# Raw five-engine pipeline for the three-layer CIN interaction: rotated x0 copies, products split between VectorE and GpSimd, PSUM-resident xk, per-engine loops with computed semaphore counts

A Trainium2 kernel in raw Bass, reviewed for correctness before it was run.

## The reference

~~~python
import numpy as np
import jax
import jax.numpy as jnp
def _softmax(x, axis=-1):
    return jax.nn.softmax(x, axis=axis)
def _gelu(x):
    return jax.nn.gelu(x, approximate=True)
def _silu(x):
    return jax.nn.silu(x)
def _sigmoid(x):
    return jax.nn.sigmoid(x)
def _layernorm(x, axis=-1, eps=1e-05):
    m = jnp.mean(x, axis=axis, keepdims=True)
    v = jnp.var(x, axis=axis, keepdims=True)
    return (x - m) / jnp.sqrt(v + eps)
def _scatter_add(tgt, idx, src, axis=0):
    return tgt.at[idx].add(src)
def _segment_sum(src, seg, n):
    return jax.ops.segment_sum(src, seg, n)
kernel_name = 'mk_rec_standalone_d1_rec_r8_3f2cf4'
def setup_inputs(seed: int=0):
    np.random.seed(seed)
    _w = jnp.asarray
    def _rec_inputs():
        import jax
        import jax.numpy as jnp
        _rk = jax.random.key(seed)
        r_embeddings = 7.22013e-05 + 1.00017 * jax.random.normal(jax.random.fold_in(_rk, 1), (2048, 32, 16), jnp.float32)
        return r_embeddings
    r_embeddings = _rec_inputs()
    def _L0_rec_setup():
        import jax, jax.numpy as jnp
        import numpy as np
        B, M, D = (2048, 32, 16)
        LAYERS = [64, 64, 64]
        key = jax.random.key(seed)
        ks = jax.random.split(key, 4)
        inp = {'embeddings': jax.random.normal(ks[0], (B, M, D), dtype=jnp.float32)}
        hk_1 = M
        for i, hk in enumerate(LAYERS):
            scale = (2.0 / (M * hk_1 + hk)) ** 0.5
            inp[f'W{i}'] = jax.random.normal(ks[i + 1], (M, hk_1, hk), dtype=jnp.float32) * scale
            hk_1 = hk
        return inp
    _L0_rec_all = _L0_rec_setup()
    _L0_rec_in = {k: v for k, v in _L0_rec_all.items() if k in ('W0', 'W1', 'W2')}
    del _L0_rec_all
    return {'r_embeddings': r_embeddings, 'L0_rec_W0': _L0_rec_in['W0'], 'L0_rec_W1': _L0_rec_in['W1'], 'L0_rec_W2': _L0_rec_in['W2']}
def reference(r_embeddings, L0_rec_W0, L0_rec_W1, L0_rec_W2):
    import jax
    import jax.numpy as jnp
    def _L0_rec_ref(embeddings, W0, W1, W2):
        import jax, jax.numpy as jnp
        import numpy as np
        B, M, D = (2048, 32, 16)
        LAYERS = [64, 64, 64]
        x0 = embeddings
        xk = x0
        outs = []
        for W in (W0, W1, W2):
            xk = jax.nn.relu(jnp.einsum('bmd,bhd,mhk->bkd', x0, xk, W))
            outs.append(jnp.sum(xk, axis=2))
        return jnp.concatenate(outs, axis=1)
    y = _L0_rec_ref(r_embeddings, L0_rec_W0, L0_rec_W1, L0_rec_W2)
    return y
_drawn_inputs = setup_inputs
def setup_inputs(seed=0):
    import zlib
    import numpy as np
    out = dict(_drawn_inputs(seed))
    spreads = {}
    factors = {}
    for name, (base, spread) in spreads.items():
        noise = np.random.default_rng([zlib.crc32(name.encode()), seed]).standard_normal(out[name].shape)
        drawn = base * np.exp(spread * noise) if base else spread * noise
        out[name] = jnp.asarray(drawn.astype(out[name].dtype))
    for name, factor in factors.items():
        out[name] = (out[name] * factor).astype(out[name].dtype)
    return out
~~~

## The kernel

A first version; none has passed the check yet.

The kernel computes three layers of relu(sum over m,h of x0[m]·xk[h]·W[m,h,k]) and sums each layer over d. Rotated copies of x0 sit in SBUF, so 32 rotations times 32 partitions cover every (m,h) pair. VectorE multiplies them by xk held in PSUM, GpSimd takes part of the second half from an SBUF copy, and TensorE contracts the products with matching rotated weights. Layer 0 folds the symmetric pairs into 17 rotations. Six stages per period interleave two column pairs across layers, with all ordering expressed as closed-form semaphore counts over a peeled first period, five trips of three periods and a final stage.

~~~python
from contextlib import ExitStack
import concourse.bass as bass
from concourse import mybir
B, M, D, K = 2048, 32, 16, 64
Q = 4
BLK = 512
PAIRW = 2 * BLK
NPAIR = B * D // PAIRW
BB = BLK // D
A = M // Q
A0 = 5
NPERIOD = NPAIR // 2
PER_TRIP = 3
TRIPS = (NPERIOD - 1) // PER_TRIP
NX = 3
NZV, NZP = 3, 4
CH = 2
POOL_CH = 3
VEC_CH = 5
STAGES = [(0, 0), (2, -1), (0, 1), (1, 0), (1, 1), (2, 0)]
VEC_START = [0, 3, 8, 11, 16, 21]
VEC_ALL = 26
VEC_CHUNKS = [(0, 0), (0, 2), (0, 4), (1, 6), (0, 6)]
VEC_CHUNKS0 = [(0, 0), (0, 2), (0, 4)]
PE_ORDER = [("v", 0), ("g", 0), ("v", 1), ("v", 2), ("g", 1), ("v", 3), ("v", 4), ("g", 2)]
PE_ORDER0 = [("v", 0), ("v", 1), ("v", 2)]
class When:
    def __init__(self, tc, u=None):
        self.tc, self.u = tc, u
    def n(self, per_period, const):
        v = per_period * self.tc + const
        return v if self.u is None else self.u * (per_period * PER_TRIP) + v
    def back(self, periods):
        return When(self.tc - periods, self.u)
def set_ord(t, k):
    return (3, k // 2) if k % 2 == 0 else (3, k // 2 - 1)
def user_before(w, k):
    return (k - 2, 0) if k >= 2 and not (w.tc == 0 and k == 3) else (k + 4, 1)
def big_ord(k):
    return {1: -1, 3: 0, 4: 1, 5: 2}[k]
def vec_ord(tc, k):
    if tc == NPERIOD:
        return -VEC_CH
    return VEC_START[k] - (0 if tc == 0 and k == 0 else 5)
def vec_made(w, k, chunks):
    return w.n(VEC_ALL, vec_ord(w.tc, k) + chunks)
def pool_made(w, k, chunks=POOL_CH):
    return w.n(4 * POOL_CH, POOL_CH * big_ord(k) + chunks)
def landed(w, times):
    return 32 * times if w.u is None else w.u * 64 + 32 * times
def chunks_of(k):
    return VEC_CHUNKS if STAGES[k][0] else VEC_CHUNKS0
def half0_chunks(k):
    return 1 + max(i for i, (s, _) in enumerate(chunks_of(k)) if s == 0)
def half1_chunks(k):
    return 1 + max(i for i, (s, _) in enumerate(chunks_of(k)) if s == 1)
def build(nc, xt, w0, w0t, w1, w2, out):
    f32 = mybir.dt.float32
    ALU = mybir.AluOpType
    ACT = mybir.ActivationFunctionType
    AX = mybir.AxisListType
    N = NPAIR * PAIRW
    ctx = ExitStack()
    with ctx:
        def sb(name, shape):
            return ctx.enter_context(nc.sbuf_tensor(name, shape, f32))
        def ps(name, shape):
            return ctx.enter_context(nc.psum_tensor(name, shape, f32))
        def sem(name):
            return ctx.enter_context(nc.semaphore(name))
        twice = nc.dram_tensor("x0_twice", (2 * M, N), f32).ap()
        x0rot = sb("x0rot", [128, NX, A, PAIRW])
        x0rep = sb("x0rep", [128, 2, PAIRW])
        zv = sb("zv", [128, NZV, CH, PAIRW])
        zp = sb("zp", [128, NZP, CH, PAIRW])
        act_sb = sb("act_sb", [128, 2, BLK])
        half1 = sb("half1", [128, 2, PAIRW])
        w0_sb = sb("w0_sb", [128, A0, K])
        w0t_sb = sb("w0t_sb", [128, A0, K])
        w_sb = {1: sb("w1_sb", [128, A, 2, K]), 2: sb("w2_sb", [128, A, 2, K])}
        sums = sb("sums", [128, 3, NPAIR * BB])
        ident = sb("ident", [128, 128])
        xk0 = [ps(f"xk0_{i}", [128, PAIRW]) for i in range(2)]
        xk1 = ps("xk1", [128, PAIRW])
        acc = [ps(f"acc{i}", [128, BLK]) for i in range(2)]
        ident0 = sem("ident0")
        ident_made = sem("ident_made")
        w0_zeroed = sem("w0_zeroed")
        w0_landed = sem("w0_landed")
        w12_landed = {1: sem("w1_landed"), 2: sem("w2_landed")}
        w0_summed = sem("w0_summed")
        twice_made = [sem(f"twice_made{i}") for i in range(4)]
        x_landed = [[sem(f"x_landed{s}_{g}") for g in range(A // CH)] for s in range(NX)]
        rep_landed = [sem(f"rep_landed{i}") for i in range(2)]
        xk0_ready = [sem(f"xk0_ready{i}") for i in range(2)]
        xk1_ready = sem("xk1_ready")
        gates_passed = sem("gates_passed")
        half1_ready = sem("half1_ready")
        zv_ready, zv_used = sem("zv_ready"), sem("zv_used")
        zp_ready, zp_used = sem("zp_ready"), sem("zp_used")
        act_ready = [sem(f"act_ready{i}") for i in range(2)]
        act_summed = [sem(f"act_summed{i}") for i in range(2)]
        out_turned, out_copied, out_stored = sem("out_turned"), sem("out_copied"), sem("out_stored")
        def turned(g):
            bank = [xk0[0], xk0[1], xk1][(g // 2) % 3]
            return bank[:, BLK * (g % 2):BLK * (g % 2) + 3 * 128]
        block = ctx.enter_context(nc.Block())
        @block.sync
        def _(sp):
            cuts = [0, 2] + [2 + 10 * i for i in (1, 2, 3)]
            def make_twice(i):
                lo, hi = cuts[i] * PAIRW, cuts[i + 1] * PAIRW
                src = xt[:, lo:hi].unsqueeze(0).to_broadcast([2, M, hi - lo])
                dst = twice[:, lo:hi].rearrange("(two m) n -> two m n", two=2)
                sp.dma_start(dst, src).then_inc(twice_made[i], 16)
            def load_pair(p, slot, parity):
                cols = bass.ds(p * PAIRW, PAIRW)
                src = twice[0:M, cols].unsqueeze(0).to_broadcast([Q, M, PAIRW])
                sp.dma_start(x0rep[:, parity, :], src).then_inc(rep_landed[parity], 16)
                for a in range(A):
                    rows = [twice[Q * a + q:Q * a + q + M, cols] for q in range(Q)]
                    src = bass.AP(tensor=rows[0].tensor, offset=rows[0].offset, ap=[[N, Q], [N, M], [1, PAIRW]])
                    sp.dma_start(x0rot[:, slot, a, :], src).then_inc(x_landed[slot][a // CH], 16)
            make_twice(0)
            sp.wait_ge(w0_zeroed, 2)
            sp.dma_start(w0_sb[:, 0:4, :], w0[:, 0:4, :]).then_inc(w0_landed, 16)
            sp.dma_start(w0_sb[0:32, 4, :], w0[0:32, 4, :]).then_inc(w0_landed, 16)
            sp.dma_start(w0t_sb[32:128, 0, :], w0t[32:128, 0, :]).then_inc(w0_landed, 16)
            sp.dma_start(w0t_sb[:, 1:4, :], w0t[:, 1:4, :]).then_inc(w0_landed, 16)
            sp.wait_ge(twice_made[0], 16)
            load_pair(0, 0, 0)
            load_pair(1, 1, 1)
            sp.dma_start(w_sb[1][:], w1).then_inc(w12_landed[1], 16)
            sp.dma_start(w_sb[2][:], w2).then_inc(w12_landed[2], 16)
            make_twice(1)
            sp.wait_ge(twice_made[1], 16)
            sp.wait_ge(xk0_ready[0], 1)
            load_pair(2, 2, 0)
            make_twice(2)
            make_twice(3)
            sp.wait_ge(twice_made[2], 16)
            def next_pair(p, u=None):
                k, t = (5, (p - 3) // 2) if (p - 3) % 2 == 0 else (1, (p - 2) // 2)
                copied = When((p - 2) // 2, u).n(3, (p - 2) % 2 + 1)
                read_vec, read_pool = vec_made(When(t, u), k, VEC_CH), pool_made(When(t, u), k)
                sp.wait_ge(xk0_ready[0], copied)
                sp.sem_inc(gates_passed, 1)
                sp.wait_ge(zv_ready, read_vec)
                sp.sem_inc(gates_passed, 1)
                sp.wait_ge(zp_ready, read_pool)
                sp.sem_inc(gates_passed, 1)
                sp.wait_ge(twice_made[3], 16)
                load_pair(p if u is None else u * 6 + p, p % NX, p % 2)
            next_pair(3)
            with sp.Fori(0, 4) as u:
                for i in range(6):
                    next_pair(4 + i, u)
            for p in range(28, NPAIR):
                next_pair(p)
        @block.gpsimd
        def _(pool):
            nc.gpsimd.memset(w0_sb[:, 4, :], 0.0).then_inc(w0_zeroed, 1)
            nc.gpsimd.memset(w0t_sb[:], 0.0).then_inc(w0_zeroed, 1)
            nc.gpsimd.memset(ident[:], 0.0).then_inc(ident0, 1)
            pool.wait_ge(ident0, 1)
            nc.gpsimd.affine_select(out=ident[:], in_=ident[:], compare_op=ALU.not_equal, fill=1.0, base=0,
                                    pattern=[[-1, 128]], channel_multiplier=1).then_inc(ident_made, 1)
            def stage(w, k):
                layer, dp = STAGES[k]
                pc = 2 * w.tc + dp
                slot, times = pc % NX, pc // NX + 1
                o = big_ord(k)
                pool.wait_ge(half1_ready, w.n(4, o + 1))
                for c in range(POOL_CH):
                    if layer == 1:
                        pool.wait_ge(x_landed[slot][c], landed(w, times))
                    z = POOL_CH * (4 * w.tc + o) + c
                    if z >= NZP:
                        pool.wait_ge(zp_used, w.n(12, POOL_CH * o + c + 1 - NZP))
                    zi = z % NZP
                    i = nc.gpsimd.tensor_tensor(
                        zp[:, zi], x0rot[:, slot, CH * c:CH * c + CH, :],
                        half1[:, o % 2, :].unsqueeze(1).to_broadcast([128, CH, PAIRW]), ALU.mult)
                    i.then_inc(zp_ready, 1)
            def period(w):
                for k in (1, 3, 4, 5):
                    if not (w.tc == 0 and k == 1):
                        stage(w, k)
            period(When(0))
            with pool.Fori(0, TRIPS) as u:
                for j in range(PER_TRIP):
                    period(When(1 + j, u))
            stage(When(NPERIOD), 1)
        @block.vector
        def _(dve):
            dve.wait_ge(w0_landed, 64)
            nc.vector.tensor_tensor(w0_sb[:], w0_sb[:], w0t_sb[:], ALU.add).then_inc(w0_summed, 1)
            def sum_over_d(w, k):
                layer, dp = STAGES[k]
                per, c = set_ord(w, k)
                dve.wait_ge(act_ready[k % 2], w.n(per, c + 1))
                col = w.n(2 * BB, dp * BB)
                nc.vector.tensor_reduce(sums[:, layer, bass.ds(col, BB)],
                                        act_sb[:, k % 2, :].rearrange("p (b d) -> p b d", d=D),
                                        axis=AX.X, op=ALU.add).then_inc(act_summed[k % 2], 1)
            def stage(w, k):
                layer, dp = STAGES[k]
                pc = 2 * w.tc + dp
                slot, times = pc % NX, pc // NX + 1
                per, c0 = set_ord(w, k)
                zo = vec_ord(w.tc, k)
                chunks = VEC_CHUNKS if layer else VEC_CHUNKS0
                for c, (s, a) in enumerate(chunks):
                    if c == 0:
                        dve.wait_ge(xk0_ready[k % 2], w.n(per, c0 + 1))
                    if s == 1:
                        dve.wait_ge(xk1_ready, w.n(4, big_ord(k) + 1))
                    if layer < 2:
                        dve.wait_ge(x_landed[slot][a // CH], landed(w, times))
                    z = VEC_ALL * w.tc + zo + c
                    if z >= NZV:
                        dve.wait_ge(zv_used, w.n(VEC_ALL, zo + c + 1 - NZV))
                    na = CH if layer else min(CH, A0 - a)
                    xk = xk1 if s else xk0[k % 2]
                    i = nc.vector.tensor_tensor(
                        zv[:, z % NZV, 0:na], x0rot[:, slot, a:a + na, :],
                        xk[:, :].unsqueeze(1).to_broadcast([128, na, PAIRW]), ALU.mult)
                    i.then_inc(zv_ready, 1)
                    if c == 0:
                        if k >= 2 and not (w.tc == 0 and k == 3):
                            sum_over_d(w, k - 2)
                        elif k < 2 and w.tc > 0 and not (w.tc == NPERIOD):
                            sum_over_d(When(w.tc - 1, w.u), k + 4)
            def period(w):
                for k in range(6):
                    if not (w.tc == 0 and k == 1):
                        stage(w, k)
            period(When(0))
            with dve.Fori(0, TRIPS) as u:
                for j in range(PER_TRIP):
                    period(When(1 + j, u))
            sum_over_d(When(NPERIOD - 1), 4)
            stage(When(NPERIOD), 1)
            sum_over_d(When(NPERIOD - 1), 5)
            sum_over_d(When(NPERIOD), 1)
        @block.scalar
        def _(act):
            def relu(w, k):
                layer = STAGES[k][0]
                per, c = set_ord(w, k)
                if layer:
                    act.wait_ge(zp_used, pool_made(w, k))
                else:
                    act.wait_ge(zv_used, vec_made(w, k, len(VEC_CHUNKS0)))
                if w.u is not None or 3 * w.tc + c > 0:
                    act.wait_ge(act_summed[k % 2], w.n(per, c))
                readers = {2: 3, 4: 4, 5: 5, 0: 1}
                if k in readers and (k or w.tc):
                    kr = readers[k]
                    rper, rc = set_ord(w, kr)
                    act.wait_ge(half1_ready, w.n(4, big_ord(kr) + 1))
                    act.wait_ge(xk0_ready[kr % 2], w.n(rper, rc + 1))
                nc.scalar.activation(act_sb[:, k % 2, :], acc[k % 2][:, :], ACT.Relu).then_inc(act_ready[k % 2], 1)
            def source(k):
                return {3: (0, 0), 4: (2, 0), 5: (3, 0), 1: (4, 1)}[k]
            def wait_source(w, k):
                ks, back = source(k)
                per, c = set_ord(w, ks)
                act.wait_ge(act_ready[ks % 2], w.n(per, c + 1 - per * back))
                return ks % 2
            def fill(dst, parity, half):
                for blk in range(2):
                    row = K * blk + 32 * half
                    for q in range(Q):
                        last = nc.scalar.copy(dst[32 * q:32 * q + 32, BLK * blk:BLK * blk + BLK],
                                              act_sb[row:row + 32, parity, :])
                return last
            def fill_half1(w, k):
                parity = wait_source(w, k)
                o = big_ord(k)
                if w.u is not None or 4 * w.tc + o >= 2:
                    kb, back = {1: (4, 1), 3: (5, 1), 4: (1, 0), 5: (3, 0)}[k]
                    act.wait_ge(zp_ready, pool_made(w.back(back), kb))
                    act.wait_ge(xk1_ready, w.n(4, o - 1))
                fill(half1[:, o % 2, :], parity, 1).then_inc(half1_ready, 1)
            def fill_xk0(w, k):
                parity = wait_source(w, k)
                per, c = set_ord(w, k)
                if w.u is not None or 3 * w.tc + c > 0:
                    kb, back = user_before(w, k)
                    act.wait_ge(zv_ready, vec_made(w.back(back), kb, half0_chunks(kb)))
                fill(xk0[k % 2], parity, 0).then_inc(xk0_ready[k % 2], 1)
            def fill_xk1(w, k):
                o = big_ord(k)
                act.wait_ge(half1_ready, w.n(4, o + 1))
                if w.u is not None or 4 * w.tc + o > 0:
                    kb, back = {1: (5, 1), 3: (1, 0) if w.tc else (None, 0), 4: (3, 0), 5: (4, 0)}[k]
                    act.wait_ge(zv_ready, vec_made(w.back(back), kb, half1_chunks(kb)))
                for blk in range(2):
                    last = nc.scalar.copy(xk1[:, BLK * blk:BLK * blk + BLK],
                                          half1[:, o % 2, BLK * blk:BLK * blk + BLK])
                last.then_inc(xk1_ready, 1)
            def fill_x0(w, k):
                e = STAGES[k][1]
                per, c = set_ord(w, k)
                act.wait_ge(rep_landed[e], w.n(16, 16))
                if w.u is not None or 3 * w.tc + c > 0:
                    kb, back = user_before(w, k)
                    act.wait_ge(zv_ready, vec_made(w.back(back), kb, half0_chunks(kb)))
                for blk in range(2):
                    last = nc.scalar.copy(xk0[k % 2][:, BLK * blk:BLK * blk + BLK],
                                          x0rep[:, e, BLK * blk:BLK * blk + BLK])
                last.then_inc(xk0_ready[k % 2], 1)
            def period(w):
                first = w.tc == 0
                before = When(w.tc - 1, w.u)
                if not first:
                    fill_half1(w, 1)
                fill_x0(w, 0)
                if not first:
                    fill_xk0(w, 1)
                    relu(before, 5)
                    fill_xk1(w, 1)
                relu(w, 0)
                fill_x0(w, 2)
                fill_half1(w, 3)
                fill_xk0(w, 3)
                fill_xk1(w, 3)
                if not first:
                    relu(w, 1)
                relu(w, 2)
                fill_half1(w, 4)
                fill_xk0(w, 4)
                fill_xk1(w, 4)
                relu(w, 3)
                fill_half1(w, 5)
                fill_xk0(w, 5)
                fill_xk1(w, 5)
                relu(w, 4)
            period(When(0))
            with act.Fori(0, TRIPS) as u:
                for j in range(PER_TRIP):
                    period(When(1 + j, u))
            end = When(NPERIOD)
            fill_half1(end, 1)
            fill_xk0(end, 1)
            relu(When(NPERIOD - 1), 5)
            fill_xk1(end, 1)
            relu(end, 1)
            rows = zv[:, :, :, :].rearrange("p z a n -> p (z a n)")[:, 0:8 * 2 * 3 * K].rearrange(
                "p (g blk l k) -> p g blk l k", g=8, blk=2, l=3)
            for g in range(8):
                act.wait_ge(out_turned, g + 1)
                src = turned(g).rearrange("p (l blk k) -> p blk l k", l=3, blk=2)
                nc.scalar.copy(rows[:, g, 0], src[:, 0]).then_inc(out_copied, 1)
                nc.scalar.copy(rows[:, g, 1], src[:, 1]).then_inc(out_copied, 1)
                act.wait_ge(out_copied, 2 * g + 2)
                dst = out.rearrange("(blk g p) c -> g p blk c", blk=2, p=128)
                act.dma_start(dst[g], rows[:, g].rearrange("p blk l k -> p blk (l k)")).then_inc(out_stored, 16)
            act.wait_ge(out_stored, 8 * 16)
        @block.tensor
        def _(pe):
            def stage(w, k):
                layer, dp = STAGES[k]
                per, c0 = set_ord(w, k)
                if w.u is not None or 3 * w.tc + c0 > 0:
                    pe.wait_ge(act_ready[k % 2], w.n(per, c0))
                order = PE_ORDER if layer else PE_ORDER0
                for pos, (who, c) in enumerate(order):
                    if who == "v":
                        zo = vec_ord(w.tc, k)
                        pe.wait_ge(zv_ready, w.n(VEC_ALL, zo + c + 1))
                        s, a0 = (VEC_CHUNKS if layer else VEC_CHUNKS0)[c]
                        z = zv[:, (VEC_ALL * w.tc + zo + c) % NZV]
                    else:
                        o = big_ord(k)
                        pe.wait_ge(zp_ready, w.n(12, POOL_CH * o + c + 1))
                        s, a0 = 1, CH * c
                        z = zp[:, (POOL_CH * (4 * w.tc + o) + c) % NZP]
                    na = CH if layer else min(CH, A0 - a0)
                    for i in range(na):
                        lhsT = w_sb[layer][:, a0 + i, s, :] if layer else w0_sb[:, a0 + i, :]
                        first, end = pos == 0 and i == 0, pos == len(order) - 1 and i == na - 1
                        for blk in range(2):
                            last = nc.tensor.matmul(acc[k % 2][K * blk:K * blk + K, :], lhsT,
                                                    z[:, i, BLK * blk:BLK * blk + BLK], start=first, stop=end)
                    last.then_inc(zv_used if who == "v" else zp_used, 1)
            def period(w):
                for k in range(6):
                    if not (w.tc == 0 and k == 1):
                        if w.tc == 0 and k == 3:
                            pe.wait_ge(w12_landed[1], 16)
                        if w.tc == 0 and k == 5:
                            pe.wait_ge(w12_landed[2], 16)
                        stage(w, k)
            pe.wait_ge(w0_summed, 1)
            period(When(0))
            with pe.Fori(0, TRIPS) as u:
                for j in range(PER_TRIP):
                    period(When(1 + j, u))
            stage(When(NPERIOD), 1)
            pe.wait_ge(ident_made, 1)
            pe.wait_ge(act_summed[0], 3 * NPERIOD)
            pe.wait_ge(act_summed[1], 3 * NPERIOD)
            for g in range(8):
                if g >= 6:
                    pe.wait_ge(out_copied, 2 * (g - 6) + 2)
                for layer in range(3):
                    last = nc.tensor.transpose(turned(g)[:, 128 * layer:128 * layer + 128],
                                               sums[:, layer, 128 * g:128 * g + 128], ident[:])
                last.then_inc(out_turned, 1)
def kernel(r_embeddings, L0_rec_W0, L0_rec_W1, L0_rec_W2):
    import numpy as np
    import concourse.bacc as bacc
    from concourse.bass_utils import run_bass_kernel_spmd as run
    x = np.asarray(r_embeddings).reshape(2, NPAIR, BB, M, D)
    xt = np.ascontiguousarray(x.transpose(3, 1, 0, 2, 4).reshape(M, NPAIR * PAIRW))
    q, r, a, s = np.ix_(range(Q), range(32), range(A), range(2))
    w1 = np.ascontiguousarray(np.asarray(L0_rec_W1)[(r + Q * a + q) % M, 32 * s + r].reshape(128, A, 2, K))
    w2 = np.ascontiguousarray(np.asarray(L0_rec_W2)[(r + Q * a + q) % M, 32 * s + r].reshape(128, A, 2, K))
    q, r, a = np.ix_(range(Q), range(32), range(A))
    m, h = (r + Q * a + q) % M, r + 0 * a + 0 * q
    w0 = np.ascontiguousarray(np.asarray(L0_rec_W0)[m, h].reshape(128, A, K))
    w0t = np.ascontiguousarray(np.asarray(L0_rec_W0)[h, m].reshape(128, A, K))
    nc = bacc.Bacc("TRN2", target_bir_lowering=False, num_devices=1)
    arrays = {"xt": xt, "w0": w0, "w0t": w0t, "w1": w1, "w2": w2}
    args = [nc.dram_tensor(n, v.shape, mybir.dt.from_np(v.dtype), kind="ExternalInput").ap() for n, v in arrays.items()]
    args.append(nc.dram_tensor("out", (B, 3 * K), mybir.dt.float32, kind="ExternalOutput").ap())
    build(nc, *args)
    return run(nc, [arrays], core_ids=[0]).results[0]["out"]
~~~

## The check

The check is the build for the chip, then a run in the instruction-level simulator with its race detector on. The run must end, and the outputs must be finite and agree with the reference within bounds. The ways it can end:

A. it passes
B. a data race: two accesses to the same memory (SBUF, PSUM or DRAM) that nothing orders, a PSUM bank conflict among them
C. a semaphore race: a wait that different increments can meet, or an increment or clear that is not ordered with a wait and can change what the wait sees
D. deadlock or hang: instructions wait on each other for ever, whether the build finds the cycle, the simulator stops, or the run times out
E. NaN or inf turns up in an output or on the way
F. wrong values: finite, but they differ from the reference by more than the check allows
G. a read of memory that was never written or still holds another tile's data, or an access out of bounds
H. the build refuses the kernel: no space, an operand or instruction that the hardware rules do not allow, or a check of the builder such as low-precision accumulation
I. the chip stops the program with an error

## The review, before the run

**Space.** SBUF per partition is 96 (`x0rot`) + 8 + 24 + 32 + 4 + 8 + 2.5 + 8 + 12 + 0.5 = 195 KiB. The Trainium skill's SBUF page leaves about 208. PSUM is 2+2+2+1+1 = 8 banks, exactly full.

**Chunk counts.** Period 0 makes 21 VectorE chunks and later periods 26. `vec_ord` gives 21 for (1,0), 24 for (1,1) and 411 for the tail, and 21+15·26 = 411. Pool makes 9+180+3 = 192, and `pool_made(16,1)` is 192. A trip advances 78 and 36 chunks, divisible by `NZV`=3 and `NZP`=4, so the static slot indices hold. `w.back(1)` from tc=1 reaches `vec_ord(0,k)` only for k=4 or 5, never the special k=0 case.

**x0rot and x0rep.** Pair p overwrites the slot of pair p-3. `next_pair` waits for that pair's layer-2 stage on both readers (`read_vec`, `read_pool`). `copied` covers x0rep: p=4 gives 4, which is `fill_x0` of pair 2. The loop covers 4..27 and the tail 28..31. `landed` adds 64 per trip, which is two loads of 32. Each `x_landed` wait covers both DMAs sharing that semaphore.

**zv and zp.** Writers wait for `zv_used` or `zp_used` at z-2 or z-3, and PE waits for the matching ready count. The half-written layer-0 slot is read only up to `na`=1.

**xk0, xk1, half1.** Each refill waits for the last reading chunk of the previous user: 5 or 3 for half 0, 4 for half 1. half1 alternates by `o % 2` and waits for both Pool and `fill_xk1`. ACT's own read-after-write goes through `half1_ready` and `act_ready`.

**acc and act_sb.** PE waits for the previous relu of that parity. The relu waits on the stage's last PE chunk, which is `("g", 2)` for layers 1 and 2. It also waits on `act_summed`, and on its own earlier fills through `readers`. The order odd 5, 1, 3 agrees with `set_ord`. Both parities total 48, matching `3 * NPERIOD`. The two accumulation groups in one acc bank use partitions 0–63 and 64–127, so by the skill's PSUM page their start flags do not clear each other.

**Deadlock.** Following ACT through a period, each wait depends on fills and relus already issued. relu(t-1,5) needs only fills from period t-1. relu(t,0) needs sum(t-1,4), which VectorE issues after k0 chunk 0. The tail has VectorE waiting for `xk1_ready` 64, filled after relu(15,5), whose own needs end with period 15.

**Layout.** Weight indices match `twice[Q*a+q+r]`. Layer 0 omits w0t at rotation 0 and uses only w0 at rotation 16, so no pair is counted twice. The memsets precede the partial weight loads through `w0_zeroed`, and VectorE waits for 64.

**Tail.** Transposes wait for VectorE's last reduction, hence for all xk reads. Banks reused at g=6 and 7 wait for both copies. `rows` overlays zv only after `out_turned`, which follows every matmul.

**Numerics.** Everything is fp32. Every `sums` column is written: k=5 gives even pairs and k=1 odd ones, pair 31 in the tail.

**Least trust.** `load_pair` pairs a `[4, 32, 1024]` DRAM source with a `[128, 1024]` SBUF destination and relies on the builder to match the shapes. Its hand-built `bass.AP` must also carry a register-dependent `rows[0].offset`. The element order is right and the last address stays inside 64 rows. Whether the builder accepts both is the one thing the code cannot show. A lesser risk is a detector that treats DRAM column slices of `twice` as overlapping while later `make_twice` pieces are in flight, although the bytes are disjoint.

Chances: A 0.63, B 0.09, C 0.04, D 0.05, E 0.01, F 0.04, G 0.02, H 0.11, I 0.01.

Forecast: A

## The result

The version passed the check.

## Why

The version ran to its end with values inside the bounds, and the build and race detector raised nothing. No earlier try and no run with a part removed is shown. The reasons below come from reading the code, and every "would have" is not run.

**The count at the tail.** Period 0 makes 21 VectorE chunks and each later period makes 26, so 411 exist when the last (2,-1) stage begins. `vec_ord` returns `-VEC_CH` at `NPERIOD`, and 26·16 − 5 = 411. Without that case the stage would start at 414, because `VEC_START[1]` − 5 is −2. VectorE's first wait on `zv_used` in that stage would then be for 412, while TensorE can only have used 411, and TensorE would wait for `zv_ready` ≥ 415. Neither could move.

**x0 slots.** Pair p overwrites the slot of pair p−3. `next_pair` waits on both `read_vec` and `read_pool`, the last layer-2 chunks of pair p−3 on VectorE and GpSimd. VectorE and GpSimd progress separately, so dropping either wait would leave that engine's last reads unordered against the DMA. The two DMAs that share an `x_landed` semaphore are covered by one wait for 32 per load, and the same gate keeps the next load's increments away until those reads end.

**PSUM refills.** In `VEC_CHUNKS` the chunk `(1, 6)` stands before `(0, 6)`, so the last half-0 read is chunk 4. `half0_chunks` computes 5 from the list and `half1_chunks` computes 4. A hand-written 4 for half 0 would have let ScalarE refill `xk0` under VectorE's last read.

**act_sb.** Two parities are reused by six stages. `readers = {2: 3, 4: 4, 5: 5, 0: 1}` names the fills that must have read a buffer before it is rewritten. `relu` 1 and 3 are absent because they overwrite layer-2 results, which no fill reads. `act_summed` covers the reduction on VectorE.

**Accumulators.** TensorE waits for `act_ready[k % 2]` of the previous stage of that parity, and `relu` waits for the stage's last chunk. The two blocks occupy partitions 0–63 and 64–127. The PSUM page says a start flag clears only the quadrants that the matmul writes, so neither group clears the other.

**One increment for many instructions.** `fill` issues eight copies and only the last carries `then_inc`. The matmul groups do the same. This is sound only if each engine finishes in program order. The PSUM page says that matmuls complete in program order; of ScalarE it says that the queue is strict FIFO. The race detector accepted both uses.

**Output.** Columns of `turned(g)` repeat at g = 6 and 7, after `out_copied` reaches 2 and 4. `rows` overlays `zv` only after `out_turned`, which follows every matmul.

**The builder.** It accepted the broadcast DMA shapes and the `bass.AP` with a loop-dependent offset.

The evidence does not settle which waits are redundant or how close to the bounds the values came. `gates_passed` receives 87 increments (29 calls of three) and nothing waits on it. Nothing shown says whether it is needed.

## On a chip

Nothing shown ran on a chip, so PSUM collisions remain open there: the Trainium skill's PSUM page says the hardware raises an error and can return wrong data when two engines touch one bank and quadrant at once, and here only the semaphore counts prevent that. Speed is open too, since the SBUF page says VectorE and GpSimd share an SBUF port pair, but the one-input-in-PSUM form of the VectorE products was not timed in anything shown.

## The review in hindsight

The forecast was right. A step that carried much of it was working the closed-form counts out at the seams: "vec_ord gives 21 for (1,0), 24 for (1,1) and 411 for the tail, and 21+15·26 = 411", together with the check that 78 and 36 chunks per trip divide by `NZV` and `NZP`. Those numbers rule out a miscount of VectorE chunks at the tail and a shift of the static slot indices from trip to trip.

Its least trusted place, the shapes and the loop-dependent offset in `load_pair`, turned out to be accepted, as did the disjoint column pieces of `twice`.

One link was left unsaid. The review treats each fill as finished when its ready semaphore rises, yet `fill` puts the increment on only the last of eight copies. The conclusion needed in-order completion on ScalarE, and the review did not state it. `gates_passed`, which no engine waits on, was also passed over; that did no harm to the forecast.

## What to carry to other kernels

Where semaphore targets are formulas over loop trips, evaluate them at the peeled first period, the first and second trip and the tail, and compare each with the number of increments really issued by then. Derive "last reader" counts from the chunk list itself, because the reading order may differ from the half or slot order. When a DMA refills a buffer that two engines read, look for a wait on each of them, and when one increment stands for several instructions, state the in-order completion it relies on.
